# Decoder layer: causal attention, windowed cross-attention, and a latent-expert feed-forward block

A Trainium2 kernel in raw Bass, and a series of changes to it. Each change is traced through the code, then its result is given.

The kernel runs three phases one after another, `attention_phase`, `window_phase` and `expert_phase`, which pass their rows through two internal DRAM tensors. Each phase gives every engine its own instruction stream: the sync engine moves rows, the tensor engine fills PSUM banks, the scalar and vector engines drain them, and the gpsimd engine transforms what lies in SBUF. The streams step through 8 duos of 256 tokens, or 16 pairs of 128 in the window phase, by way of `steps`, which loops over the full slots and unrolls the last ones. Beyond the order of each queue, the order between instructions of a phase comes from hand-written semaphores; `Banks` computes the thresholds under which several units share one PSUM bank. The Trainium skill's page "PSUM — Partial Sum Buffer" supplies the two facts these rest on: the vector queue is strict FIFO, and an increment attached to an engine instruction fires on its completion.

## The inputs

The reference program's inputs, by name, type and shape:

~~~text
x: float32 [32, 64, 512]
ctx_4096: float32 [32, 64, 512]
L0_attn_Wq: float32 [512, 512]
L0_attn_bq: float32 [512]
L0_attn_Wk: float32 [512, 512]
L0_attn_bk: float32 [512]
L0_attn_Wv: float32 [512, 512]
L0_attn_bv: float32 [512]
L0_attn_Wo: float32 [512, 512]
L0_attn_bo: float32 [512]
L0_xattn_Wq: float32 [64, 64]
L0_xattn_bq: float32 [64]
L0_xattn_Wk: float32 [64, 64]
L0_xattn_bk: float32 [64]
L0_xattn_Wv: float32 [64, 64]
L0_xattn_bv: float32 [64]
L0_xattn_Wo: float32 [64, 64]
L0_xattn_bo: float32 [64]
L0_ffn_gate_w: float32 [512, 8]
L0_ffn_up_w: float32 [512, 1024]
L0_ffn_down_w: float32 [1024, 512]
L0_ffn_fc1_w: float32 [512, 256]
L0_ffn_fc2_w: float32 [256, 512]
L0_ffn_expert_w: float32 [256, 256]
L0_ffn_ln_gamma: float32 [512]
L0_ffn_ln_beta: float32 [512]
~~~

## The kernel

This version passes the check below. Parts that the changes do not touch are left out, as marked.

~~~python
from contextlib import ExitStack
import concourse.bass as bass
from concourse import mybir
BATCH, SEQ, DIM = 32, 64, 512
P = 128
TOKENS = BATCH * SEQ
PAIRS = TOKENS // P
DUOS = PAIRS // 2
KC = DIM // P
HEADS, HD = 32, 16
GROUPS = HEADS * HD // P
GH = HEADS // GROUPS
XH, XHD, WIN = 8, 8, 16
PADL = WIN // 2
BH = 2 * XH
HALF = P // BH
INT, LAT, NE = 1024, 256, 8
IC, LC = INT // P, LAT // P
LN_EPS = 1e-5
MASKED = -1e30
F32 = mybir.dt.float32
F32R = mybir.dt.float32r
BF16 = mybir.dt.bfloat16
ALU = mybir.AluOpType
ACT = mybir.ActivationFunctionType
AX_X = mybir.AxisListType.X
def wait(eng, sem, value):
    if isinstance(value, int) and value <= 0:
        return
    eng.wait_ge(sem, value)
class Banks:
    def __init__(self, nc, ctx, name, tiles, slot, early, last):
        self.tiles, self.at, self.last = tiles, slot, last
        self.full = [ctx.enter_context(nc.semaphore(f"{name}_full{b}")) for b in range(len(tiles))]
        self.freed = [ctx.enter_context(nc.semaphore(f"{name}_freed{b}")) for b in range(len(tiles))]
        self.early = early
        self.order = list(slot)
    def tile(self, unit):
        return self.tiles[self.at[unit]]
    def before(self, unit, m):
        same = [u for u in self.order if self.at[u] == self.at[unit]]
        ahead = [u for u in same if u in self.early]
        if unit in self.early:
            if isinstance(m, int) and m == 0:
                return ahead.index(unit)
            return (m - 1) * len(same) + len(ahead) + same.index(unit)
        if isinstance(m, int) and m == self.last:
            return m * len(same) + len(ahead) + [u for u in same if u not in ahead].index(unit)
        return m * len(same) + len(ahead) + same.index(unit)
    def wait_free(self, eng, unit, m):
        wait(eng, self.freed[self.at[unit]], self.before(unit, m))
    def wait_full(self, eng, unit, m):
        wait(eng, self.full[self.at[unit]], self.before(unit, m) + 1)
    def wait_read(self, eng, unit, m):
        wait(eng, self.freed[self.at[unit]], self.before(unit, m) + 1)
    def full_sem(self, unit):
        return self.full[self.at[unit]]
    def freed_sem(self, unit):
        return self.freed[self.at[unit]]
def steps(eng, slot, first, last_full, last):
    with eng.Fori(first, last_full + 1) as d:
        slot(d)
    for d in range(last_full + 1, last + 1):
        slot(d)
def split3(pe, out, lhs, rhs, chunks, start=True, stop=True):
    passes = [(a, b) for c in range(chunks) for a, b in ((0, 0), (0, 1), (1, 0))]
    last = None
    for n, (a, b) in enumerate(passes):
        c = n // 3
        last = pe.matmul(out, lhs(a, c), rhs(b, c), start=start and n == 0, stop=stop and n == len(passes) - 1)
    return last
def attention_phase(nc, psum, x, wqT, bq, wkT, bk, wvT, bv, woT, bo, y):
    x_d = x.rearrange("(d p t) f -> d t p f", p=2, t=P)
    y_t = y.rearrange("(n t) f -> n t f", t=P)
    with ExitStack() as ctx:
        def sb(name, shape, dt=F32):
            return ctx.enter_context(nc.sbuf_tensor(f"a_{name}", shape, dt))
        def sem(name):
            return ctx.enter_context(nc.semaphore(f"a_{name}"))
# ... lines 80 to 86 left out
        pow_half, eps = sb("pow_half", [P, 2]), sb("eps", [P, 2])
        carrier = sb("carrier", [P, 1])
        xin, xres = sb("xin", [P, 2, DIM]), sb("xres", [P, 2, DIM])
        stats, mv = sb("stats", [P, 2, 6]), sb("mv", [P, 2, 2])
# ... lines 91 to 103 left out
        A_UNITS = ["X0", "X1", "K0", "K1", "K2", "K3", "Q0", "Q1", "Q2", "Q3", "V0", "V1"]
        ORDER = (["X0", "X1", "K0", "K1", "K2", "K3"] + [f"P0{g}" for g in range(4)] + ["O0"]
                 + ["Q0", "Q1", "Q2", "Q3", "Y0", "V0"] + [f"P1{g}" for g in range(4)] + ["O1", "V1", "Y1"])
        work = Banks(nc, ctx, "a_work", psum[4:8], {u: n % 4 for n, u in enumerate(ORDER)}, A_UNITS, DUOS - 1)
        w_loaded = [sem(f"w_loaded{i}") for i in range(2)]
        w_hi, w_lo = sem("w_hi"), sem("w_lo")
# ... lines 110 to 113 left out
        res_biased = [sem(f"res_biased{p}") for p in range(2)]
        stats_done, aggr_done, veps_done, rstd_done = sem("stats_done"), sem("aggr_done"), sem("veps_done"), sem("rstd_done")
        xln_ready, xhi_ready = sem("xln_ready"), sem("xhi_ready")
        kbd_ready = sem("kbd_ready")
# ... lines 118 to 125 left out
        def _(sp):
            sp.dma_start(xin[:], x_d[0]).then_inc(x_loaded, 16)
            srcs = (wkT, wqT, wvT, woT)
            for n in range(2):
                sp.dma_start(stage[n][:], srcs[n].rearrange("(k p) n -> p k n", p=P)).then_inc(w_loaded[n], 16)
            sp.dma_start(bk_col[:], bk).then_inc(bias_loaded, 16)
            sp.dma_start(bq_col[:], bq).then_inc(bias_loaded, 16)
            sp.dma_start(bv_row[:], bv.partition_broadcast(P)).then_inc(bias_loaded, 16)
            sp.dma_start(bo_row[:], bo.partition_broadcast(P)).then_inc(bias_loaded, 16)
            for n in range(2, 4):
                wait(sp, w_lo, n - 1)
                sp.dma_start(stage[n % 2][:], srcs[n].rearrange("(k p) n -> p k n", p=P)).then_inc(w_loaded[n % 2], 16)
            wait(sp, xln_ready, 2)
            sp.dma_start(xin[:], x_d[1]).then_inc(x_loaded, 16)
            for p in range(2):
                sp.dma_start(xres[:, p, :], x_d[0][:, p, :]).then_inc(res_loaded[p], 16)
            def slot(d):
                if not isinstance(d, int) or d < DUOS - 2:
                    wait(sp, xln_ready, 2 * d + 4)
                    sp.dma_start(xin[:], x_d[d + 2]).then_inc(x_loaded, 16)
                for p in range(2):
                    work.wait_read(sp, f"Y{p}", d)
                    sp.dma_start(y_t[d * 2 + p], yo[:, p, :]).then_inc(y_stored[p], 16)
                    if not isinstance(d, int) or d < DUOS - 1:
                        sp.dma_start(xres[:, p, :], x_d[d + 1][:, p, :]).then_inc(res_loaded[p], 16)
            steps(sp, slot, 0, DUOS - 3, DUOS - 1)
            for p in range(2):
                sp.wait_ge(y_stored[p], 16 * DUOS)
        @block.gpsimd
        def _(pool):
            pool.memset(ident[:], 0.0).then_inc(const_step, 1)
            pool.memset(causal[:], 0.0).then_inc(const_step, 1)
            pool.memset(head_of[:], 1.0).then_inc(const_step, 1)
            pool.memset(pow_half[:], -0.5).then_inc(pow_ready, 1)
            pool.memset(eps[:], LN_EPS).then_inc(pow_ready, 1)
            pool.wait_ge(const_step, 3)
            pool.affine_select(out=ident[:], in_=ident[:], compare_op=ALU.not_equal, fill=1.0, base=0,
# ... lines 163 to 184 left out
            def normalise(m, p, g):
                wait(pool, rs_ready, 8 * m + 4 * p + g + 1)
                pool.tensor_tensor(prob[:, g], prob[:, g], rs[:, g].unsqueeze(2).to_broadcast([P, GH, SEQ]),
                                   ALU.mult).then_inc(prob_ready, 1)
            pool.wait_ge(pow_ready, 2)
            rstd_of(0)
            def slot(d):
                if not isinstance(d, int) or d < DUOS - 1:
                    rstd_of(d + 1)
                for p in range(2):
                    for g in range(4):
                        normalise(d, p, g)
                    bias_residual(d, p)
            steps(pool, slot, 0, DUOS - 2, DUOS - 1)
        @block.scalar
        def _(act):
            for n, name in enumerate("kqvo"):
                wait(act, w_loaded[n % 2], 16 * (n // 2) + 16)
                act.activation(w_hl[name][0][:], stage[n % 2][:], ACT.Copy).then_inc(w_hi, 1)
            act.wait_ge(bias_loaded, 64)
            act.activation(bq_col[:], bq_col[:], ACT.Copy, scale=HD ** -0.5).then_inc(bias_scaled, 1)
            act.wait_ge(zeros_ready, 2)
            def x_hi(m, p):
                work.wait_full(act, f"X{p}", m)
                act.activation(xT[0][:, :, p * P:(p + 1) * P], work.tile(f"X{p}")[:].rearrange("p (k t) -> p k t", k=KC),
                               ACT.Copy).then_inc(xhi_ready, 1)
            def k_out(m, c):
# ... lines 212 to 214 left out
                act.activation(kT[:, c, :], work.tile(f"K{c}")[:, 0:2 * P], ACT.Identity,
                               bias=bk_col[:, c:c + 1]).then_inc(work.freed_sem(f"K{c}"), 1)
            def q_out(m, c):
                work.wait_full(act, f"Q{c}", m)
                act.wait_ge(bias_scaled, 1)
                act.activation(qz[:, :, c, 0:4:3, :],
                               work.tile(f"Q{c}")[:, 0:2 * P].rearrange("p (a b t) -> p a b t", a=2, b=2),
# ... lines 222 to 225 left out
            def probT_out(m, p, g):
                u = f"P{p}{g}"
                work.wait_full(act, u, m)
                act.activation(probT[:, g], work.tile(u)[:].rearrange("p (j t) -> p j t", j=4), ACT.Copy)\
                   .then_inc(work.freed_sem(u), 1)
            def o_hi(m, p):
                work.wait_full(act, f"O{p}", m)
                act.activation(oT[0][:], work.tile(f"O{p}")[:].rearrange("p (g t) -> p g t", g=4), ACT.Copy)\
                   .then_inc(ohi_ready, 1)
# ... lines 235 to 242 left out
            def slot(d):
                more = not isinstance(d, int) or d < DUOS - 1
                for g in range(4):
                    exp(d, 0, g)
                if more:
                    project(d + 1)
                for g in range(4):
                    probT_out(d, 0, g)
                o_hi(d, 0)
                for g in range(4):
                    exp(d, 1, g)
                if more:
                    for c in range(4):
                        q_out(d + 1, c)
                for g in range(4):
                    probT_out(d, 1, g)
                o_hi(d, 1)
            steps(act, slot, 0, DUOS - 2, DUOS - 1)
        @block.vector
        def _(dve):
            dve.memset(qz[:], 0.0).then_inc(zeros_ready, 1)
            dve.memset(vbd[:], 0.0).then_inc(zeros_ready, 1)
            def layernorm(m):
                wait(dve, x_loaded, 16 * m + 16)
                for p in range(2):
                    dve.bn_stats(stats[:, p, :], xin[:, p, :]).then_inc(stats_done, 1)
                wait(dve, stats_done, 2 * m + 2)
                dve.memset(carrier[:, 0:1], 0.0)
                for p in range(2):
                    dve.bn_aggr(mv[:, p, :], stats[:, p, :]).then_inc(aggr_done, 1)
            def apply_norm(m):
                wait(dve, rstd_done, m + 1)
                wait(dve, xhi_ready, 2 * m)
                for p in range(2):
                    dve.tensor_scalar(xln[:, p, :], xin[:, p, :], mv[:, p, 0:1], rstd[:, p:p + 1],
                                      ALU.subtract, ALU.mult).then_inc(xln_ready, 1)
            def x_lo(m, p):
                wait(dve, xhi_ready, 2 * m + p + 1)
                dve.tensor_tensor(xT[1][:, :, p * P:(p + 1) * P], work.tile(f"X{p}")[:].rearrange("p (k t) -> p k t", k=KC),
                                  xT[0][:, :, p * P:(p + 1) * P].bitcast(F32), ALU.subtract)\
                   .then_inc(work.freed_sem(f"X{p}"), 1)
# ... lines 284 to 292 left out
            def values_out(m, p):
                u = f"V{p}"
                work.wait_full(dve, u, m)
                for b in range(2):
                    for par in range(2):
                        cols = slice(b * SEQ, (b + 1) * SEQ)
                        ins = dve.tensor_tensor(
                            vbd[par * SEQ:(par + 1) * SEQ, p, b, :, par, :],
                            work.tile(u)[cols, :].rearrange("p (j r d) -> p j r d", r=2, d=HD)[:, :, par, :],
# ... lines 302 to 326 left out
            def o_lo(m, p):
                wait(dve, ohi_ready, 2 * m + p + 1)
                dve.tensor_tensor(oT[1][:], work.tile(f"O{p}")[:].rearrange("p (g t) -> p g t", g=4),
                                  oT[0][:].bitcast(F32), ALU.subtract).then_inc(work.freed_sem(f"O{p}"), 1)
            def y_out(m, p):
                u = f"Y{p}"
                work.wait_full(dve, u, m)
                wait(dve, res_biased[p], m + 1)
                wait(dve, y_stored[p], 16 * m)
                dve.tensor_tensor(yo[:, p, :], work.tile(u)[:], xres[:, p, :], ALU.add).then_inc(work.freed_sem(u), 1)
# ... lines 337 to 352 left out
            def slot(d):
                more = not isinstance(d, int) or d < DUOS - 1
                if more:
                    layernorm(d + 1)
                    apply_norm(d + 1)
                softmax(d, 0)
                if more:
                    x_lo(d + 1, 0)
                    x_lo(d + 1, 1)
                    spread_keys(d + 1, 0)
                o_lo(d, 0)
                softmax(d, 1)
                if more:
                    spread_keys(d + 1, 1)
                y_out(d, 0)
                if more:
                    values_out(d + 1, 0)
                o_lo(d, 1)
                if more:
                    values_out(d + 1, 1)
                y_out(d, 1)
            steps(dve, slot, 0, DUOS - 2, DUOS - 1)
        @block.tensor
        def _(pe):
            def x_transposes(m, p):
                u = f"X{p}"
                wait(pe, xln_ready, 2 * m + p + 1)
                work.wait_free(pe, u, m)
                for c in range(KC):
                    ins = pe.transpose(work.tile(u)[:, c * P:(c + 1) * P], xln[:, p, c * P:(c + 1) * P], ident[:])
                ins.then_inc(work.full_sem(u), 1)
            def transposed(m, name, c):
                u = f"{name}{c}"
# ... lines 386 to 390 left out
                split3(pe, work.tile(u)[:, 0:2 * P], lambda a, k: w[a][:, k, c * P:(c + 1) * P],
                       lambda b, k: xT[b][:, k, :], KC).then_inc(work.full_sem(u), 1)
            def values(m, p):
                u = f"V{p}"
                work.wait_free(pe, u, m)
                split3(pe, work.tile(u)[:], lambda a, k: xT[a][:, k, p * P:(p + 1) * P],
# ... lines 397 to 408 left out
            def prob_transposes(m, p, g):
# ... lines 410 to 412 left out
                for j in range(4):
                    ins = pe.transpose(work.tile(u)[:, j * P:(j + 1) * P], prob[:, g, 2 * j:2 * j + 2, :], ident[:])
                ins.then_inc(work.full_sem(u), 1)
            def attend(m, p):
# ... lines 417 to 419 left out
                for g in range(4):
                    work.wait_read(pe, f"P{p}{g}", m)
                    for j in range(4):
                        for b in range(2):
                            at = g * P + b * SEQ
                            ins = pe.matmul(work.tile(u)[32 * j:32 * j + 32, at:at + SEQ],
# ... lines 426 to 428 left out
            def out_projection(m, p):
# ... lines 430 to 432 left out
                split3(pe, work.tile(u)[:], lambda a, k: oT[a][:, k, :],
# ... lines 434 to 447 left out
            def slot(d):
                more = not isinstance(d, int) or d < DUOS - 1
                scores(d, 0)
                if more:
                    for p in range(2):
                        x_transposes(d + 1, p)
                    for c in range(4):
                        transposed(d + 1, "K", c)
                for g in range(4):
                    prob_transposes(d, 0, g)
                attend(d, 0)
                scores(d, 1)
                if more:
                    for c in range(4):
                        transposed(d + 1, "Q", c)
                out_projection(d, 0)
                if more:
                    values(d + 1, 0)
                for g in range(4):
                    prob_transposes(d, 1, g)
                attend(d, 1)
                if more:
                    values(d + 1, 1)
                out_projection(d, 1)
            steps(pe, slot, 0, DUOS - 2, DUOS - 1)
def window_phase(nc, psum, x, cond, wqT, bq, wkT, bk, wvT, bv, woT, bo, y):
    x_t, c_t, y_t = (a.rearrange("(n t) f -> n t f", t=P) for a in (x, cond, y))
    LAST = PAIRS - 1
    with ExitStack() as ctx:
        def sb(name, shape, dt=F32):
            return ctx.enter_context(nc.sbuf_tensor(f"b_{name}", shape, dt))
        def sem(name):
            return ctx.enter_context(nc.semaphore(f"b_{name}"))
        w_two = {n: sb(f"w{n}", [P, P]) for n in "qkvo"}
        bias = {n: sb(f"bias_{n}", [P, 1]) for n in "qkvo"}
        ident = sb("ident", [P, P])
# ... lines 484 to 486 left out
        pow_half, eps = sb("pow_half", [P, 1]), sb("eps", [P, 1])
        carrier = sb("carrier", [P, 1])
        xin, cin, cin_v, xres = (sb(n, [P, DIM]) for n in ("xin", "cin", "cin_v", "xres"))
        stats, mv = sb("stats", [P, 6]), sb("mv", [P, 2])
# ... lines 491 to 501 left out
        work = Banks(nc, ctx, "b_work", psum[5:8],
                     {"T0": 0, "T1": 1, "Q": 2, "K": 0, "V": 1, "R0": 2, "R1": 0}, ["Q", "K"], LAST)
        w_zeroed, w_loaded, bias_loaded = sem("w_zeroed"), sem("w_loaded"), sem("bias_loaded")
        const_step, const_ready, pad_zeroed = sem("const_step"), sem("const_ready"), sem("pad_zeroed")
        pow_ready = sem("pow_ready")
        x_loaded, c_loaded, cv_loaded, res_loaded = sem("x_loaded"), sem("c_loaded"), sem("cv_loaded"), sem("res_loaded")
        stats_done, aggr_done, veps_done, rstd_done = sem("stats_done"), sem("aggr_done"), sem("veps_done"), sem("rstd_done")
        xln_ready = sem("xln_ready")
        prod_dve, prod_pool = sem("prod_dve"), sem("prod_pool")
# ... lines 511 to 519 left out
        def at_most(m, n):
            return not isinstance(m, int) or m <= n
        block = ctx.enter_context(nc.Block())
        @block.sync
        def _(sp):
# ... lines 525 to 536 left out
            def more_input(i):
                if at_most(i, LAST - 3):
                    wait(sp, xln_ready, i + 3)
                    sp.dma_start(xin[:], x_t[i + 3]).then_inc(x_loaded, 16)
                    work.wait_full(sp, "K", i + 2)
                    sp.dma_start(cin[:], c_t[i + 3]).then_inc(c_loaded, 16)
                if at_most(i, LAST - 2):
                    work.wait_full(sp, "V", i + 1)
                    sp.dma_start(cin_v[:], c_t[i + 2]).then_inc(cv_loaded, 16)
# ... lines 546 to 548 left out
                    sp.dma_start(xin[:], x_t[1]).then_inc(x_loaded, 16)
                    work.wait_full(sp, "K", 0)
                    sp.dma_start(cin[:], c_t[1]).then_inc(c_loaded, 16)
                else:
                    more_input(i)
            def slot(i):
                more_input(i)
                wait(sp, y_ready, i + 1)
                sp.dma_start(y_t[i], yo[:]).then_inc(y_stored, 16)
                if at_most(i, LAST - 1):
                    sp.dma_start(xres[:], x_t[i + 1]).then_inc(res_loaded, 16)
            steps(sp, slot, 0, LAST - 3, LAST)
            sp.wait_ge(y_stored, 16 * PAIRS)
        def add_norm_pool(pool, m):
            wait(pool, aggr_done, m + 1)
            pool.tensor_tensor(veps[:], mv[:, 1:2], eps[:], ALU.add).then_inc(veps_done, 1)
            wait(pool, veps_done, m + 1)
            pool.tensor_tensor(rstd[:], veps[:], pow_half[:], ALU.pow).then_inc(rstd_done, 1)
        def product(eng, m, w, done):
            if w < 2:
                work.wait_read(eng, "Q", m)
                work.wait_read(eng, "K", m)
                eng.wait_ge(pad_zeroed, 2)
            if not (isinstance(m, int) and m == 0):
                wait(eng, summed, WIN * m - WIN + w + 1)
            eng.tensor_tensor(prod[:, w, :], q[:], kpad[:, w:w + DIM], ALU.mult).then_inc(done, 1)
        @block.gpsimd
        def _(pool):
# ... lines 577 to 604 left out
            def normalise(m):
                for a in range(2):
                    wait(pool, rs_ready, 2 * m + a + 1)
                    pool.tensor_tensor(prob[:, a], prob[:, a],
                                       rs[:, a].unsqueeze(2).to_broadcast([P, 2, WIN, BH]), ALU.mult)\
                        .then_inc(prob_ready, 1)
            def slot(i):
                for w in range(1, WIN, 2):
                    if at_most(i, LAST - 1):
                        product(pool, i + 1, w, prod_pool)
                    for par in range(2):
                        wait(pool, pv_ready[par], 8 * i + w // 2 + 1)
                    pool.tensor_tensor(pv[:, w - 1, :], pv[:, w - 1, :], pv[:, w, :], ALU.add).then_inc(pairs_added, 1)
                    if w == 1 and at_most(i, LAST - 2):
                        add_norm_pool(pool, i + 2)
                if at_most(i, LAST - 1):
                    normalise(i + 1)
            normalise(0)
            steps(pool, slot, 0, LAST - 2, LAST)
        @block.scalar
        def _(act):
            act.wait_ge(bias_loaded, 128)
            act.wait_ge(pad_zeroed, 2)
            def q_out(m):
                work.wait_full(act, "Q", m)
                wait(act, prod_dve, 8 * m)
                wait(act, prod_pool, 8 * m)
                act.activation(q[:], work.tile("Q")[:], ACT.Identity, bias=bias["q"][:, 0:1])\
                   .then_inc(work.freed_sem("Q"), 1)
            def k_out(m):
                work.wait_full(act, "K", m)
                act.activation(kpad[:, PADL:PADL + DIM], work.tile("K")[:], ACT.Identity, bias=bias["k"][:, 0:1])\
                   .then_inc(work.freed_sem("K"), 1)
            def v_out(m):
# ... lines 639 to 641 left out
                act.activation(vpad[:, PADL:PADL + DIM], work.tile("V")[:], ACT.Identity, bias=bias["v"][:, 0:1])\
# ... lines 643 to 651 left out
            def prob_hi(m):
                for h in range(2):
                    work.wait_full(act, f"R{h}", m)
                    act.activation(probT[0][:, h, :], work.tile(f"R{h}")[:], ACT.Copy).then_inc(phi_ready, 1)
            q_out(0)
            k_out(0)
            def slot(i):
                if at_most(i, LAST - 1):
                    dots_to_sbuf(i + 1)
                    exp(i + 1)
                if at_most(i, LAST - 2):
                    q_out(i + 2)
                    k_out(i + 2)
                if at_most(i, LAST - 1):
                    v_out(i + 1)
                    prob_hi(i + 1)
            slot(-1)
            steps(act, slot, 0, LAST - 2, LAST)
        @block.vector
        def _(dve):
            dve.memset(kpad[:], 0.0).then_inc(pad_zeroed, 1)
            dve.memset(vpad[:], 0.0).then_inc(pad_zeroed, 1)
            def layernorm(m):
                wait(dve, x_loaded, 16 * m + 16)
                dve.bn_stats(stats[:], xin[:]).then_inc(stats_done, 1)
                wait(dve, stats_done, m + 1)
                dve.memset(carrier[:], 0.0)
                dve.bn_aggr(mv[:], stats[:]).then_inc(aggr_done, 1)
            def apply_norm(m):
                wait(dve, rstd_done, m + 1)
                if not (isinstance(m, int) and m == 0):
                    work.wait_full(dve, "Q", m - 1)
                dve.tensor_scalar(xln[:], xin[:], mv[:, 0:1], rstd[:, 0:1], ALU.subtract, ALU.mult)\
                   .then_inc(xln_ready, 1)
            def softmax(m):
                for a in range(2):
                    u = f"T{a}"
                    work.wait_full(dve, u, m)
                    s = work.tile(u)[:].rearrange("p (t w b) -> p t w b", t=2, w=WIN)
# ... lines 691 to 699 left out
            def prob_lo(m):
                for h in range(2):
                    u = f"R{h}"
                    wait(dve, phi_ready, 2 * m + h + 1)
                    dve.tensor_tensor(probT[1][:, h, :], work.tile(u)[:], probT[0][:, h, :].bitcast(F32),
# ... lines 705 to 714 left out
            def y_out(i):
                wait(dve, y_full, i + 1)
                wait(dve, res_loaded, 16 * i + 16)
                wait(dve, y_stored, 16 * i)
                dve.scalar_tensor_tensor(yo[:], y_bank[:], bias["o"][:, 0:1], xres[:], ALU.add, ALU.add)\
                   .then_inc(y_ready, 1)
# ... lines 721 to 729 left out
            def slot(i):
                for w in range(WIN):
                    if w % 2 == 0 and at_most(i, LAST - 1):
                        product(dve, i + 1, w, prod_dve)
                    weigh(i, w)
                    if w == 1 and at_most(i, LAST - 2):
                        layernorm(i + 2)
                    if w == 5 and at_most(i, LAST - 2):
                        apply_norm(i + 2)
                    if w >= 6 and w % 4 == 2:
                        add_fours(i, (w - 6) // 4)
                if at_most(i, LAST - 1):
                    softmax(i + 1)
                add_fours(i, 3)
                if at_most(i, LAST - 1):
                    prob_lo(i + 1)
                y_out(i)
            steps(dve, slot, 0, LAST - 2, LAST)
        @block.tensor
        def _(pe):
            def pointwise(m, u, rhs):
                work.wait_free(pe, u, m)
                pe.matmul(work.tile(u)[:], w_two[u.lower()][:], rhs[:], start=True, stop=True)\
                  .then_inc(work.full_sem(u), 1)
            def query_key(m):
                wait(pe, xln_ready, m + 1)
                pointwise(m, "Q", xln)
                wait(pe, c_loaded, 16 * m + 16)
                pointwise(m, "K", cin)
# ... lines 759 to 769 left out
            def turn(m):
                for h in range(2):
                    wait(pe, dots_out[h], m + 1)
                for a in range(2):
                    u = f"T{a}"
                    work.wait_free(pe, u, m)
                    for t in range(2):
                        for h in range(2):
                            ins = pe.transpose(work.tile(u)[:, (2 * t + h) * P:(2 * t + h + 1) * P],
                                               dots[:, h, (2 * a + t) * P:(2 * a + t + 1) * P], ident[:])
                    ins.then_inc(work.full_sem(u), 1)
            def turn_back(m):
                wait(pe, prob_ready, 2 * m + 2)
                for h in range(2):
                    u = f"R{h}"
                    work.wait_free(pe, u, m)
                    for a in range(2):
                        for t in range(2):
                            ins = pe.transpose(work.tile(u)[:, (2 * a + t) * P:(2 * a + t + 1) * P],
# ... lines 789 to 815 left out
            def slot(i):
                for w in range(WIN):
                    spread(i, w)
                    if at_most(i, LAST - 1):
                        head_sums(i + 1, w)
                    if w >= 8 and w % 4 == 0:
                        project(i, (w - 8) // 4)
                if at_most(i, LAST - 1):
                    turn(i + 1)
                project(i, 2)
                if at_most(i, LAST - 2):
                    query_key(i + 2)
                if at_most(i, LAST - 1):
                    value(i + 1)
                project(i, 3)
                if at_most(i, LAST - 1):
                    turn_back(i + 1)
            steps(pe, slot, 0, LAST - 2, LAST)
def expert_phase(nc, psum, x, gate, up, down, fc1T, expertT, fc2, gamma, beta, y):
    x_d = x.rearrange("(d p t) f -> d t p f", p=2, t=P)
    y_t = y.rearrange("(n t) f -> n t f", t=P)
    with ExitStack() as ctx:
        def sb(name, shape, dt=F32):
            return ctx.enter_context(nc.sbuf_tensor(f"c_{name}", shape, dt))
        def sem(name):
            return ctx.enter_context(nc.semaphore(f"c_{name}"))
        PARTS = ("hi", "lo")
        up_w = [sb(f"up_{s}", [P, KC, INT], F32R) for s in PARTS]
        down_w = [sb(f"down_{s}", [P, IC, DIM], F32R) for s in PARTS]
        gate_w = [sb(f"gate_{s}", [P, KC, NE], F32R) for s in PARTS]
        lat_w = [sb(f"lat_{s}", [P, KC, DIM], F32R) for s in PARTS]
        HSTAGE = KC * INT // 2
# ... lines 848 to 852 left out
        ident, pow_half, eps = sb("ident", [P, P]), sb("pow_half", [P, 2]), sb("eps", [P, 2])
        carrier = sb("carrier", [P, 5])
        xin, xres, xln = (sb(n, [P, 2, DIM]) for n in ("xin", "xres", "xln"))
        stats, mv = sb("stats", [P, 2, 6]), sb("mv", [P, 2, 2])
# ... lines 857 to 867 left out
        bank_of.update({"G0": 6, "R0": 4, "G1": 6, "R1": 5, "X0": 4, "X1": 5, "D0": 7, "D1": 6})
        work = Banks(nc, ctx, "c_work", psum, bank_of, ["X0", "X1"], DUOS - 1)
        const_step, pow_ready = sem("const_step"), sem("pow_ready")
        small_loaded, row_loaded = sem("small_loaded"), sem("row_loaded")
# ... lines 872 to 876 left out
        res_biased = [sem(f"res_biased{p}") for p in range(2)]
        stats_done, aggr_done, veps_done, rstd_done = sem("stats_done"), sem("aggr_done"), sem("veps_done"), sem("rstd_done")
        xln_ready, xhi_ready = sem("xln_ready"), sem("xhi_ready")
        relu_done = sem("relu_done")
# ... lines 881 to 894 left out
        def _(sp):
            sp.dma_start(xin[:], x_d[0]).then_inc(x_loaded, 16)
            sp.dma_start(expert_f[:], expertT.rearrange("(k p) n -> p k n", p=P)).then_inc(small_loaded, 16)
            sp.dma_start(fc2_f[:], fc2.rearrange("(k p) n -> p k n", p=P)).then_inc(small_loaded, 16)
            sp.dma_start(fc1_f[:], fc1T.rearrange("(k p) n -> p k n", p=P)).then_inc(small_loaded, 16)
            sp.dma_start(gate_f[:], gate.rearrange("(k p) n -> p k n", p=P)).then_inc(small_loaded, 16)
            for n, (_, src) in enumerate(loads):
                if n >= 3:
                    wait(sp, w_lo, n - 3 + 2)
                sp.dma_start(stage[n % 3][:].rearrange("p (k n) -> p k n", n=src.shape[2]), src)\
                  .then_inc(stage_loaded[n % 3], 16)
            sp.dma_start(gamma_row[:], gamma.partition_broadcast(P)).then_inc(row_loaded, 16)
            sp.dma_start(beta_row[:], beta.partition_broadcast(P)).then_inc(row_loaded, 16)
            wait(sp, xln_ready, 2)
            sp.dma_start(xin[:], x_d[1]).then_inc(x_loaded, 16)
            for p in range(2):
                sp.dma_start(xres[:, p, :], x_d[0][:, p, :]).then_inc(res_loaded[p], 16)
            def slot(d):
                if not isinstance(d, int) or d < DUOS - 2:
                    wait(sp, xln_ready, 2 * d + 4)
                    sp.dma_start(xin[:], x_d[d + 2]).then_inc(x_loaded, 16)
                for p in range(2):
                    wait(sp, y_ready[p], d + 1)
                    sp.dma_start(y_t[d * 2 + p], yo[:, p, :]).then_inc(y_stored[p], 16)
                    if not isinstance(d, int) or d < DUOS - 1:
                        sp.dma_start(xres[:, p, :], x_d[d + 1][:, p, :]).then_inc(res_loaded[p], 16)
            steps(sp, slot, 0, DUOS - 3, DUOS - 1)
            for p in range(2):
                sp.wait_ge(y_stored[p], 16 * DUOS)
        @block.gpsimd
        def _(pool):
            pool.memset(pow_half[:], -0.5).then_inc(pow_ready, 1)
            pool.memset(eps[:], LN_EPS).then_inc(pow_ready, 1)
            pool.memset(ident[:], 0.0).then_inc(const_step, 1)
            pool.wait_ge(const_step, 1)
            pool.affine_select(out=ident[:], in_=ident[:], compare_op=ALU.not_equal, fill=1.0, base=0,
                               pattern=[[-1, P]], channel_multiplier=1).then_inc(const_step, 1)
            def rstd_of(m):
# ... lines 933 to 949 left out
            def z_gamma(m, p):
                wait(pool, z_norm, 2 * m + p + 1)
                pool.tensor_tensor(z[:, p, :], z[:, p, :], gamma_row[:], ALU.mult).then_inc(z_scaled, 1)
            pool.wait_ge(pow_ready, 2)
            rstd_of(0)
            def slot(d):
                for c in range(IC):
                    hidden_lo(d, c)
                for p in range(2):
                    bias_residual(d, p)
                if not isinstance(d, int) or d < DUOS - 1:
                    rstd_of(d + 1)
                for p in range(2):
                    z_rstd(d, p)
                    z_gamma(d, p)
            steps(pool, slot, 0, DUOS - 2, DUOS - 1)
        @block.scalar
        def _(act):
            def tail_to_sbuf():
                for c in range(LC):
                    wait(act, tail_full, c + 1)
                    act.activation(tail_f[:, c, :], psum[c][:], ACT.Copy).then_inc(tail_out, 1)
            def lat_high():
                for c in range(KC):
                    wait(act, lat_full, c + 1)
                    act.activation(lat_w[0][:, c, :], psum[c][:], ACT.Copy).then_inc(lat_hi, 1)
            def x_hi(m, p):
                work.wait_full(act, f"X{p}", m)
                act.activation(xT[0][:, :, p * P:(p + 1) * P], work.tile(f"X{p}")[:].rearrange("p (k t) -> p k t", k=KC),
# ... lines 979 to 988 left out
            def relu_out(m, c):
                work.wait_full(act, f"H{c}", m)
                act.activation(relu[:, c % 2, :], work.tile(f"H{c}")[:, 0:2 * P], ACT.Relu).then_inc(relu_done, 1)
# ... lines 992 to 994 left out
            def routed_out(m, p):
                work.wait_full(act, f"R{p}", m)
                wait(act, route_ready, 2 * m + p + 1)
                act.activation(routed[:, p, :], work.tile(f"R{p}")[:], ACT.Copy, scale=route[:, p:p + 1])\
                   .then_inc(work.freed_sem(f"R{p}"), 1)
            def slot(d):
                relu_out(d, 0)
                for c in range(1, IC):
                    relu_out(d, c)
                    hidden_hi(d, c - 1)
                hidden_hi(d, IC - 1)
                for p in range(2):
                    routed_out(d, p)
                if not isinstance(d, int) or d < DUOS - 1:
                    for p in range(2):
                        x_hi(d + 1, p)
            steps(act, slot, 0, DUOS - 2, DUOS - 1)
        @block.vector
        def _(dve):
            def layernorm(m):
                wait(dve, x_loaded, 16 * m + 16)
                for p in range(2):
                    dve.bn_stats(stats[:, p, :], xin[:, p, :]).then_inc(stats_done, 1)
                wait(dve, stats_done, 2 * m + 2)
                dve.memset(carrier[:, 0:1], 0.0)
                for p in range(2):
                    dve.bn_aggr(mv[:, p, :], stats[:, p, :]).then_inc(aggr_done, 1)
            def apply_norm(m):
                wait(dve, rstd_done, m + 1)
                wait(dve, xhi_ready, 2 * m)
                for p in range(2):
                    dve.tensor_scalar(xln[:, p, :], xin[:, p, :], mv[:, p, 0:1], rstd[:, p:p + 1],
                                      ALU.subtract, ALU.mult).then_inc(xln_ready, 1)
            def x_lo(m, p):
                wait(dve, xhi_ready, 2 * m + p + 1)
                dve.tensor_tensor(xT[1][:, :, p * P:(p + 1) * P], work.tile(f"X{p}")[:].rearrange("p (k t) -> p k t", k=KC),
                                  xT[0][:, :, p * P:(p + 1) * P].bitcast(F32), ALU.subtract)\
                   .then_inc(work.freed_sem(f"X{p}"), 1)
# ... lines 1033 to 1044 left out
                dve.tensor_tensor(dst[1], stage[n % 3][:], dst[0].bitcast(F32), ALU.subtract).then_inc(w_lo, 1)
            def square(m, c):
                u = f"H{c}"
                wait(dve, relu_done, 8 * m + c + 1)
                if c >= 2:
                    wait(dve, hlo_ready, 8 * m + c - 1)
                dve.scalar_tensor_tensor(hidden[:, c % 2, :], work.tile(u)[:, 0:2 * P], 0.0, relu[:, c % 2, :],
                                         ALU.max, ALU.mult).then_inc(work.freed_sem(u), 1)
            def gate_top(m, p):
                u = f"G{p}"
                work.wait_full(dve, u, m)
                dve.memset(carrier[:, 3 + p:4 + p], 0.0)
                dve.max(top[:, p, :], work.tile(u)[:, 0:NE]).then_inc(work.freed_sem(u), 1)
                work.wait_read(dve, u, m)
                dve.tensor_tensor(route[:, p:p + 1], top[:, p, 0:1], top[:, p, 1:2], ALU.add).then_inc(route_ready, 1)
            def sum_out(m, p):
                u = f"D{p}"
                work.wait_full(dve, u, m)
                work.wait_read(dve, f"R{p}", m)
                dve.tensor_tensor(z[:, p, :], work.tile(u)[:], routed[:, p, :], ALU.add).then_inc(work.freed_sem(u), 1)
                work.wait_read(dve, u, m)
                dve.bn_stats(zstats[:, p, :], z[:, p, :]).then_inc(zstats_done, 1)
                wait(dve, zstats_done, 2 * m + p + 1)
                dve.memset(carrier[:, 1 + p:2 + p], 0.0)
                dve.bn_aggr(zmv[:, p, :], zstats[:, p, :]).then_inc(zaggr_done, 1)
                wait(dve, zrstd_done, 2 * m + p + 1)
                dve.tensor_scalar(z[:, p, :], z[:, p, :], zmv[:, p, 0:1], zrstd[:, p:p + 1],
                                  ALU.subtract, ALU.mult).then_inc(z_norm, 1)
            def y_out(m, p):
                wait(dve, z_scaled, 2 * m + p + 1)
                wait(dve, res_biased[p], m + 1)
                wait(dve, y_stored[p], 16 * m)
                dve.tensor_tensor(yo[:, p, :], z[:, p, :], xres[:, p, :], ALU.add).then_inc(y_ready[p], 1)
            def slot(d):
                more = not isinstance(d, int) or d < DUOS - 1
                for c in range(IC):
                    square(d, c)
                for p in range(2):
                    gate_top(d, p)
                if more:
                    layernorm(d + 1)
                    apply_norm(d + 1)
                    for p in range(2):
                        x_lo(d + 1, p)
                for p in range(2):
                    sum_out(d, p)
                for p in range(2):
                    y_out(d, p)
            steps(dve, slot, 0, DUOS - 2, DUOS - 1)
        @block.tensor
        def _(pe):
            def x_transposes(m, p):
                u = f"X{p}"
                wait(pe, xln_ready, 2 * m + p + 1)
                work.wait_free(pe, u, m)
                for c in range(KC):
                    ins = pe.transpose(work.tile(u)[:, c * P:(c + 1) * P], xln[:, p, c * P:(c + 1) * P], ident[:])
                ins.then_inc(work.full_sem(u), 1)
            def up_chunk(m, c):
                u = f"H{c}"
# ... lines 1105 to 1108 left out
                split3(pe, work.tile(u)[:, 0:2 * P], lambda a, k: up_w[a][:, k, c * P:(c + 1) * P],
                       lambda b, k: xT[b][:, k, :], KC).then_inc(work.full_sem(u), 1)
            def from_tokens(m, p, u, w, n, left, chunks):
                work.wait_free(pe, u, m)
                split3(pe, work.tile(u)[:, 0:n], lambda a, k: left[a][:, k, p * P:(p + 1) * P],
# ... lines 1114 to 1131 left out
            def slot(d):
                for c in range(IC):
                    up_chunk(d, c)
                for p in range(2):
                    from_tokens(d, p, f"G{p}", gate_w, NE, xT, KC)
                    from_tokens(d, p, f"R{p}", lat_w, DIM, xT, KC)
                if not isinstance(d, int) or d < DUOS - 1:
                    for p in range(2):
                        x_transposes(d + 1, p)
                for p in range(2):
                    if p == 0:
                        wait(pe, hlo_ready, 8 * d + IC)
                    from_tokens(d, p, f"D{p}", down_w, DIM, hid, IC)
            steps(pe, slot, 0, DUOS - 2, DUOS - 1)
def decoder_layer(nc, x, ctx_4096, a_wqT, a_bq, a_wkT, a_bk, a_wvT, a_bv, a_woT, a_bo,
                  x_wqT, x_bq, x_wkT, x_bk, x_wvT, x_bv, x_woT, x_bo,
                  gate, up, down, fc1T, expertT, fc2, gamma, beta, out):
    after_attention = nc.dram_tensor("after_attention", [TOKENS, DIM], F32, kind="Internal").ap()
    after_window = nc.dram_tensor("after_window", [TOKENS, DIM], F32, kind="Internal").ap()
    with ExitStack() as ctx:
        psum = [ctx.enter_context(nc.psum_tensor(f"bank{b}", [P, 512], F32)) for b in range(8)]
        attention_phase(nc, psum, x, a_wqT, a_bq, a_wkT, a_bk, a_wvT, a_bv, a_woT, a_bo, after_attention)
        window_phase(nc, psum, after_attention, ctx_4096, x_wqT, x_bq, x_wkT, x_bk, x_wvT, x_bv, x_woT, x_bo,
                     after_window)
        expert_phase(nc, psum, after_window, gate, up, down, fc1T, expertT, fc2, gamma, beta, out)
def kernel(**inputs):
    import numpy as _np
    import concourse.bacc as _bacc
    from concourse import mybir as _mybir
    from concourse.bass_utils import run_bass_kernel_spmd as _run
    given = {n: _np.asarray(a) for n, a in inputs.items()}
    def turned(name):
# ... lines 1164 to 1181 left out
    for name, a in laid.items():
        arrays[f"in_{name}"] = a
        args.append(nc.dram_tensor(f"in_{name}", a.shape, _mybir.dt.from_np(a.dtype), kind="ExternalInput").ap())
    args.append(nc.dram_tensor("out_rows", [TOKENS, DIM], F32, kind="ExternalOutput").ap())
# ... lines 1186 to 1189 left out
~~~

## The check

Each version is built for the chip and then run in the instruction-level simulator with its race detector on. The run must end, and the outputs must be finite and agree with the reference within bounds. A version can fail by a data race (a PSUM bank conflict among them), a semaphore race, a deadlock, NaN or inf, wrong values, a read of memory that it has not written, or a refusal by the build. The simulator fills memory that was never written with NaN and refuses most reads of bytes that still belong to an earlier tile.

## Change 1, to the kernel above

~~~diff
--- before.py
+++ after.py
@@ -57,8 +57,9 @@
         return self.full[self.at[unit]]
     def freed_sem(self, unit):
         return self.freed[self.at[unit]]
-def steps(eng, slot, first, last_full, last):
-    with eng.Fori(first, last_full + 1) as d:
+def steps(eng, slot, last_full, last):
+    slot(0)
+    with eng.Fori(1, last_full + 1) as d:
         slot(d)
     for d in range(last_full + 1, last + 1):
         slot(d)
@@ -148,7 +149,7 @@
                     sp.dma_start(y_t[d * 2 + p], yo[:, p, :]).then_inc(y_stored[p], 16)
                     if not isinstance(d, int) or d < DUOS - 1:
                         sp.dma_start(xres[:, p, :], x_d[d + 1][:, p, :]).then_inc(res_loaded[p], 16)
-            steps(sp, slot, 0, DUOS - 3, DUOS - 1)
+            steps(sp, slot, DUOS - 3, DUOS - 1)
             for p in range(2):
                 sp.wait_ge(y_stored[p], 16 * DUOS)
         @block.gpsimd
@@ -195,7 +196,7 @@
                     for g in range(4):
                         normalise(d, p, g)
                     bias_residual(d, p)
-            steps(pool, slot, 0, DUOS - 2, DUOS - 1)
+            steps(pool, slot, DUOS - 2, DUOS - 1)
         @block.scalar
         def _(act):
             for n, name in enumerate("kqvo"):
@@ -257,7 +258,7 @@
                 for g in range(4):
                     probT_out(d, 1, g)
                 o_hi(d, 1)
-            steps(act, slot, 0, DUOS - 2, DUOS - 1)
+            steps(act, slot, DUOS - 2, DUOS - 1)
         @block.vector
         def _(dve):
             dve.memset(qz[:], 0.0).then_inc(zeros_ready, 1)
@@ -371,7 +372,7 @@
                 if more:
                     values_out(d + 1, 1)
                 y_out(d, 1)
-            steps(dve, slot, 0, DUOS - 2, DUOS - 1)
+            steps(dve, slot, DUOS - 2, DUOS - 1)
         @block.tensor
         def _(pe):
             def x_transposes(m, p):
@@ -469,7 +470,7 @@
                 if more:
                     values(d + 1, 1)
                 out_projection(d, 1)
-            steps(pe, slot, 0, DUOS - 2, DUOS - 1)
+            steps(pe, slot, DUOS - 2, DUOS - 1)
 def window_phase(nc, psum, x, cond, wqT, bq, wkT, bk, wvT, bv, woT, bo, y):
     x_t, c_t, y_t = (a.rearrange("(n t) f -> n t f", t=P) for a in (x, cond, y))
     LAST = PAIRS - 1
@@ -557,7 +558,7 @@
                 sp.dma_start(y_t[i], yo[:]).then_inc(y_stored, 16)
                 if at_most(i, LAST - 1):
                     sp.dma_start(xres[:], x_t[i + 1]).then_inc(res_loaded, 16)
-            steps(sp, slot, 0, LAST - 3, LAST)
+            steps(sp, slot, LAST - 3, LAST)
             sp.wait_ge(y_stored, 16 * PAIRS)
         def add_norm_pool(pool, m):
             wait(pool, aggr_done, m + 1)
@@ -620,7 +621,7 @@
                 if at_most(i, LAST - 1):
                     normalise(i + 1)
             normalise(0)
-            steps(pool, slot, 0, LAST - 2, LAST)
+            steps(pool, slot, LAST - 2, LAST)
         @block.scalar
         def _(act):
             act.wait_ge(bias_loaded, 128)
@@ -666,7 +667,7 @@
                     v_out(i + 1)
                     prob_hi(i + 1)
             slot(-1)
-            steps(act, slot, 0, LAST - 2, LAST)
+            steps(act, slot, LAST - 2, LAST)
         @block.vector
         def _(dve):
             dve.memset(kpad[:], 0.0).then_inc(pad_zeroed, 1)
@@ -744,7 +745,7 @@
                 if at_most(i, LAST - 1):
                     prob_lo(i + 1)
                 y_out(i)
-            steps(dve, slot, 0, LAST - 2, LAST)
+            steps(dve, slot, LAST - 2, LAST)
         @block.tensor
         def _(pe):
             def pointwise(m, u, rhs):
@@ -830,7 +831,7 @@
                 project(i, 3)
                 if at_most(i, LAST - 1):
                     turn_back(i + 1)
-            steps(pe, slot, 0, LAST - 2, LAST)
+            steps(pe, slot, LAST - 2, LAST)
 def expert_phase(nc, psum, x, gate, up, down, fc1T, expertT, fc2, gamma, beta, y):
     x_d = x.rearrange("(d p t) f -> d t p f", p=2, t=P)
     y_t = y.rearrange("(n t) f -> n t f", t=P)
@@ -918,7 +919,7 @@
                     sp.dma_start(y_t[d * 2 + p], yo[:, p, :]).then_inc(y_stored[p], 16)
                     if not isinstance(d, int) or d < DUOS - 1:
                         sp.dma_start(xres[:, p, :], x_d[d + 1][:, p, :]).then_inc(res_loaded[p], 16)
-            steps(sp, slot, 0, DUOS - 3, DUOS - 1)
+            steps(sp, slot, DUOS - 3, DUOS - 1)
             for p in range(2):
                 sp.wait_ge(y_stored[p], 16 * DUOS)
         @block.gpsimd
@@ -962,7 +963,7 @@
                 for p in range(2):
                     z_rstd(d, p)
                     z_gamma(d, p)
-            steps(pool, slot, 0, DUOS - 2, DUOS - 1)
+            steps(pool, slot, DUOS - 2, DUOS - 1)
         @block.scalar
         def _(act):
             def tail_to_sbuf():
@@ -1008,7 +1009,7 @@
                 if not isinstance(d, int) or d < DUOS - 1:
                     for p in range(2):
                         x_hi(d + 1, p)
-            steps(act, slot, 0, DUOS - 2, DUOS - 1)
+            steps(act, slot, DUOS - 2, DUOS - 1)
         @block.vector
         def _(dve):
             def layernorm(m):
@@ -1090,7 +1091,7 @@
                     sum_out(d, p)
                 for p in range(2):
                     y_out(d, p)
-            steps(dve, slot, 0, DUOS - 2, DUOS - 1)
+            steps(dve, slot, DUOS - 2, DUOS - 1)
         @block.tensor
         def _(pe):
             def x_transposes(m, p):
@@ -1142,7 +1143,7 @@
                     if p == 0:
                         wait(pe, hlo_ready, 8 * d + IC)
                     from_tokens(d, p, f"D{p}", down_w, DIM, hid, IC)
-            steps(pe, slot, 0, DUOS - 2, DUOS - 1)
+            steps(pe, slot, DUOS - 2, DUOS - 1)
 def decoder_layer(nc, x, ctx_4096, a_wqT, a_bq, a_wkT, a_bk, a_wvT, a_bv, a_woT, a_bo,
                   x_wqT, x_bq, x_wkT, x_bk, x_wvT, x_bv, x_woT, x_bo,
                   gate, up, down, fc1T, expertT, fc2, gamma, beta, out):
~~~

The change issues `slot(0)` as straight-line code in `steps`, starts the `Fori` loop at 1, and drops the `first` argument from every call in the three phases. Two things are to be checked: whether `Banks.before` gives the peeled slot's integer arguments the same thresholds the looped slot had, and whether every engine still runs each slot exactly once, in order, with the end-of-range guards intact.

The early units that `slot(0)` calls with `d + 1` = 1 in the duo phases, and with 1 or 2 in the window phase, do not take the branch for integer `m == 0`; the `wait_read` calls on `Q3`, `V0`, `V1`, `X0` and `X1` are given 0 and do take it. Attention bank 0 holds X0, K2, P02, Q1, V0 and P13, four of them early: `before("X0", 1)` is 0 * 6 + 4 + 0 = 4. Bank 3 gives `before("Y0", 0)` = 0 + 2 + 3 = 5. The looped formula yields the same numbers at trip 0, and the `self.last` branch needs 7 or 15. `wait` skips an integer threshold of 0, such as `16 * m`, which a looped wait meets at once.

With `DUOS` = 8, four engines run slot 0, trips 1 to 6, then 7; sync runs 0, 1 to 5, then 6 and 7. With `LAST` = 15 the sequences are 0, 1 to 13, 14, 15, and for sync 0, 1 to 12, 13, 14, 15. The end-of-range guards compare with upper bounds, so 0 takes the looped branch; the `m == 0` tests in the window phase's `product` and `apply_norm` are given 1 and 2 by `slot(0)`. All fifteen calls drop `first`; each slot runs once, in order.

Verdict: it passes the check.

Result: the version passed the check.

## Change 2, to the kernel above

~~~diff
--- before.py
+++ after.py
@@ -1065,7 +1065,7 @@
                 work.wait_read(dve, u, m)
                 dve.bn_stats(zstats[:, p, :], z[:, p, :]).then_inc(zstats_done, 1)
                 wait(dve, zstats_done, 2 * m + p + 1)
-                dve.memset(carrier[:, 1 + p:2 + p], 0.0)
+                dve.memset(carrier[:], 0.0)
                 dve.bn_aggr(zmv[:, p, :], zstats[:, p, :]).then_inc(zaggr_done, 1)
                 wait(dve, zrstd_done, 2 * m + p + 1)
                 dve.tensor_scalar(z[:, p, :], z[:, p, :], zmv[:, p, 0:1], zrstd[:, p:p + 1],
~~~

In the expert phase, the memset between the `zstats_done` wait and `bn_aggr` in `sum_out` now clears all five columns of `carrier` instead of column `1 + p`. Two things are to be checked: whether the earlier `carrier` writes in `gate_top` and `layernorm` are ordered before this wider write, and whether the `sum_out` write for `p = 1` is ordered after the one for `p = 0`.

Within a slot the Vector queue issues the `gate_top` memsets of columns 3 and 4, then `layernorm`'s memset of column 0, then `sum_out`. There `dve.bn_stats(zstats[:, p, :], z[:, p, :])` raises `zstats_done`, and `wait(dve, zstats_done, 2 * m + p + 1)` stands directly before the wide memset. Each duo adds two increments, so for duo 0 and `p` = 0 the threshold 1 needs exactly that `bn_stats`. It is queued behind the earlier `carrier` writes on a strict FIFO queue, so its completion covers them.

For `p` = 1 the threshold is `2 * m + 2`, reached by the second `bn_stats`, which is queued behind the first pass's memset, `bn_aggr` and `tensor_scalar`. The wait therefore orders the two wide writes.

Across slots, the `tensor_scalar` behind the last wide memset raises `z_norm`; `z_gamma` on gpsimd waits for `2 * m + p + 1` of it and raises `z_scaled`; `y_out` makes Vector wait for that. The next slot's `carrier` writes follow it.

Verdict: it passes the check.

Result: the version passed the check.

## Change 3, on top of change 1

~~~diff
--- before.py
+++ after.py
@@ -1016,9 +1016,9 @@
                 wait(dve, x_loaded, 16 * m + 16)
                 for p in range(2):
                     dve.bn_stats(stats[:, p, :], xin[:, p, :]).then_inc(stats_done, 1)
-                wait(dve, stats_done, 2 * m + 2)
-                dve.memset(carrier[:, 0:1], 0.0)
-                for p in range(2):
+                for p in range(2):
+                    wait(dve, stats_done, 2 * m + p + 1)
+                    dve.memset(carrier[:], 0.0)
                     dve.bn_aggr(mv[:, p, :], stats[:, p, :]).then_inc(aggr_done, 1)
             def apply_norm(m):
                 wait(dve, rstd_done, m + 1)
@@ -1054,7 +1054,7 @@
             def gate_top(m, p):
                 u = f"G{p}"
                 work.wait_full(dve, u, m)
-                dve.memset(carrier[:, 3 + p:4 + p], 0.0)
+                dve.memset(carrier[:], 0.0)
                 dve.max(top[:, p, :], work.tile(u)[:, 0:NE]).then_inc(work.freed_sem(u), 1)
                 work.wait_read(dve, u, m)
                 dve.tensor_tensor(route[:, p:p + 1], top[:, p, 0:1], top[:, p, 1:2], ALU.add).then_inc(route_ready, 1)
~~~

In the expert phase, `layernorm` now waits on `stats_done` and clears all of `carrier` before each `bn_aggr`, and `gate_top` clears all of `carrier` instead of one column. Two things are to be checked: whether the `gate_top` writes are ordered against every other write of `carrier`, and whether a wait in `layernorm` orders its `carrier` write for `p = 1` after that for `p = 0`.

In `gate_top` the memset is followed by `dve.max`, which releases the unit, and by `work.wait_read(dve, u, m)`, which waits for that release. Vector therefore passes G0's memset before issuing G1's, and G1's before `layernorm(d + 1)`. The later `sum_out` writes are separated from the next slot by `z_norm`, `z_gamma` and the `z_scaled` wait in `y_out`; `sum_out`'s wait on `zstats_done` also covers the preceding `layernorm`. The `gate_top` writes are ordered.

In `layernorm` with `m` = 0 the queue holds `bn_stats` for `p` = 0, which brings `stats_done` to 1, `bn_stats` for `p` = 1, which brings it to 2, then memset, `bn_aggr`, memset, `bn_aggr`. The second memset waits for 2. That count comes from an instruction queued ahead of the first memset, so it can be met while the first memset is unfinished. The intervening `bn_aggr` raises `aggr_done`, on which the loop does not wait.

Both memsets write all five columns, with no completion ordering them: a write race. Both store 0.0, so a chip would not be harmed; the detector's rule is broken.

Verdict: it fails with a data race.

Result: the version failed with a data race.

~~~text
RaceCondition: Single-core race (core 0)
WRITE(c_carrier) without proper synchronization with prior op WRITE(c_carrier) which is DVE instruction #1251, but this WRITE is only synchronized with DVE instructions through #1250.
Prior Instruction I-3990 : DVE Memset wait:S[c_stats_done]>=1 out=[dt.float32@c_carrier_set:[[5, 128], [1, 5]]] mode=Const constant=0 
Current Instruction I-3993 : DVE Memset wait:S[c_stats_done]>=2 out=[dt.float32@c_carrier_set:[[5, 128], [1, 5]]] mode=Const constant=0 
~~~

## Change 4, to the kernel above

~~~diff
--- before.py
+++ after.py
@@ -1015,9 +1015,9 @@
                 wait(dve, x_loaded, 16 * m + 16)
                 for p in range(2):
                     dve.bn_stats(stats[:, p, :], xin[:, p, :]).then_inc(stats_done, 1)
-                wait(dve, stats_done, 2 * m + 2)
-                dve.memset(carrier[:, 0:1], 0.0)
-                for p in range(2):
+                for p in range(2):
+                    wait(dve, stats_done, 2 * m + p + 1)
+                    dve.memset(carrier[:], 0.0)
                     dve.bn_aggr(mv[:, p, :], stats[:, p, :]).then_inc(aggr_done, 1)
             def apply_norm(m):
                 wait(dve, rstd_done, m + 1)
~~~

In the expert phase's `layernorm`, the single `stats_done` wait and one-column memset become a wait and a memset of all of `carrier` before each `bn_aggr`. Two things are to be checked: whether the second memset of `carrier` is ordered after the first by a wait that covers it, and whether the `carrier` writes in `gate_top` and `sum_out` are ordered against these wider ones.

For `m` = 0 both `bn_stats` instructions are queued first and raise `stats_done` to 1 and then 2. The new loop then queues a memset of `carrier[:]` behind a wait for 1, a `bn_aggr`, and a second memset of `carrier[:]` behind a wait for 2. The second wait is satisfied by the `bn_stats` of `p` = 1, which stands ahead of the first memset. The first memset carries no increment, and `bn_aggr` raises only `aggr_done`. Nothing between the two memsets therefore waits for the first to complete. The Trainium skill's page "VectorE: DVE Perf Modes" says the drain between Vector instructions is no data-visibility fence, so queue position does not supply the order.

The other writers are ordered. `gate_top` waits by `work.wait_read` for the `dve.max` behind its memset before `layernorm(d + 1)`, and `sum_out` waits on `zstats_done` from a `bn_stats` queued behind both `layernorm` memsets.

The race is between the two five-column writes inside one `layernorm` call. Both store 0.0, so a chip's data would be unharmed, but the detector's rule is broken.

Verdict: it fails with a data race.

Result: the version failed with a data race.

~~~text
RaceCondition: Single-core race (core 0)
WRITE(c_carrier) without proper synchronization with prior op WRITE(c_carrier) which is DVE instruction #1251, but this WRITE is only synchronized with DVE instructions through #1250.
Prior Instruction I-3063 : DVE Memset wait:S[c_stats_done]>=1 out=[dt.float32@c_carrier_set:[[5, 128], [1, 5]]] mode=Const constant=0 
Current Instruction I-3066 : DVE Memset wait:S[c_stats_done]>=2 out=[dt.float32@c_carrier_set:[[5, 128], [1, 5]]] mode=Const constant=0 
~~~

## Change 5, to the kernel above

~~~diff
--- before.py
+++ after.py
@@ -1053,7 +1053,7 @@
             def gate_top(m, p):
                 u = f"G{p}"
                 work.wait_full(dve, u, m)
-                dve.memset(carrier[:, 3 + p:4 + p], 0.0)
+                dve.memset(carrier[:], 0.0)
                 dve.max(top[:, p, :], work.tile(u)[:, 0:NE]).then_inc(work.freed_sem(u), 1)
                 work.wait_read(dve, u, m)
                 dve.tensor_tensor(route[:, p:p + 1], top[:, p, 0:1], top[:, p, 1:2], ALU.add).then_inc(route_ready, 1)
~~~

In the expert phase's `gate_top`, the memset before `dve.max` now clears all five columns of `carrier` instead of column `3 + p`. Two things are to be checked: whether the `work.wait_read` on `G0` orders the first `gate_top` memset before the second, and whether the one-column memsets in `layernorm` and `sum_out` are ordered against the wider write, across slots as well.

`gate_top` issues the memset, then `dve.max`, which increments the freed semaphore of the unit's bank, then `work.wait_read(dve, u, m)`. That wait asks for `before(unit, m) + 1` releases, one more than those ahead of the unit, so G0's own `dve.max` must have completed. The max is queued behind G0's wide memset on a strict FIFO queue. G1's memset is issued after the wait, so the two wide writes are ordered.

G1's `wait_read` in turn precedes `layernorm(d + 1)` and `sum_out(d, p)`, so their one-column memsets follow both wide writes. Toward the next slot, `sum_out` waits on `zstats_done` from a `bn_stats` behind `layernorm`'s memset. Its own memset lies ahead of the `tensor_scalar` that raises `z_norm`; `z_gamma` waits for that and raises `z_scaled`, and `y_out` waits for `z_scaled` before the next `gate_top`.

For duo 0, `apply_norm` raises `xln_ready` behind the memset; `x_transposes` waits for it, `x_hi` waits for the full X bank, and `x_lo` waits on `xhi_ready`. Every pair of overlapping writes has a completion between them.

Verdict: it passes the check.

Result: the version passed the check.
